# A change to a kernel

A Trainium2 kernel in raw Bass. Each change is traced through the code before it is run; then its result is given, and at the end why.

## The inputs

From the reference program:

~~~python
kernel_name = 'mk_metaformer_d1_conv_nhwc256_r4_1f0901'
~~~

The reference program's inputs, by name, type and shape:

~~~text
x: float32 [1, 128, 32, 64]
L0_conv_protein_pair: float32 [1, 128, 128, 64]
L0_conv_compound_pair: float32 [1, 32, 32, 64]
L0_conv_z_mask: float32 [1, 128, 32, 1]
L0_conv_ln_w: float32 [64]
L0_conv_ln_b: float32 [64]
L0_conv_lnc_w: float32 [32]
L0_conv_lnc_b: float32 [32]
L0_conv_g1_w: float32 [32, 64]
L0_conv_g1_b: float32 [32]
L0_conv_g2_w: float32 [32, 64]
L0_conv_g2_b: float32 [32]
L0_conv_l1_w: float32 [32, 64]
L0_conv_l1_b: float32 [32]
L0_conv_l2_w: float32 [32, 64]
L0_conv_l2_b: float32 [32]
L0_conv_eg_w: float32 [64, 64]
L0_conv_eg_b: float32 [64]
L0_conv_las_w: float32 [64, 32]
L0_conv_las_b: float32 [64]
L0_ffn_W_gat: float32 [64, 16]
L0_ffn_att_src: float32 [4, 4]
L0_ffn_att_dst: float32 [4, 4]
L0_ffn_b_gat: float32 [16]
L0_ffn_ln_gamma: float32 [16]
L0_ffn_ln_beta: float32 [16]
L0_ffn_W1: float32 [4, 64, 128]
L0_ffn_b1: float32 [4, 128]
L0_ffn_W2: float32 [4, 128, 64]
L0_ffn_b2: float32 [4, 64]
L0_ffn_edge_index: int32 [2, 262144]
~~~

## The kernel

This version passes the check below. Parts that the changes do not touch are left out, as marked.

~~~python
from contextlib import ExitStack
import concourse.bass as bass
from concourse import mybir
from concourse.alu_op_type import AluOpType as ALU
F32 = mybir.dt.float32
BF16 = mybir.dt.bfloat16
I32 = mybir.dt.int32
ACT = mybir.ActivationFunctionType
AX = mybir.AxisListType
P = 128
NC = 32
E = 64
C = 32
NODES = P * NC
LAST = NODES - 1
HEADS, EXPERTS = 4, 4
HF = HEADS * EXPERTS
ROW = HF + 2 * HEADS
HIDDEN = 2 * E
EDGES = 262144
EC = EDGES // P
OWNED = NC * NODES
NONE = -1.0e30
CH1, TAKE1 = 128, 24
NCH1 = EC // CH1
W1 = NCH1 * TAKE1
SLOTS = 176
CH2, TAKE2 = 128, 40
Y2 = P * 8
NCH2 = Y2 // CH2
W2 = NCH2 * TAKE2
RPG = 2
FEATS = 8
RPT = P // FEATS
PENALTY = 2.0 ** 17
CH3, TAKE3 = 128, 48
NCH3 = EC // CH3
W3 = NCH3 * TAKE3
OHC = 128
OHB = W3 // OHC
PAIRS = OHC // 2
REP = 32
FIRST_K = 64
PAIRS_F = EXPERTS * 4
WEIGH_FROM, WEIGH_EACH = 12, 16
DSLOT_AT = (7, 9, 10, 20)
MORE_AT = 6
PARTS = (0, 112, 152, SLOTS)
SOMETIMES = (160, 168)
OUT_PARTS = (0, 11, 21, NC)
SCAN_BEFORE = (3, 4, 4)
XT, CT = NC, NC * NC // P
TILES = XT + CT + P
GT = 16
class Tally:
    def __init__(self, sem):
        self.sem, self.n = sem, 0
    def up(self):
        self.n += 1
        return 1
def build(nc, x, pp, comp, zmask, ln_w, ln_b, lnc_w, lnc_b, g1_w, g1_b, g2_w, g2_b, l1_w, l1_b, l2_w, l2_b,
          eg_w, eg_b, las_w, las_b, W_gat, att_src, att_dst, b_gat, gamma, beta, W1_, b1, W2_, b2, edges, out,
          force_general=False):
    ctx = ExitStack()
    def sb(name, shape, dt=F32):
        return ctx.enter_context(nc.sbuf_tensor(name, shape, dt))
    def sem(name):
        return ctx.enter_context(nc.semaphore(name))
    node_rows = nc.dram_tensor("node_rows", (NODES, ROW), F32, kind="Internal").ap()
    slot_rows = nc.dram_tensor("slot_rows", (P * SLOTS, ROW), F32, kind="Internal").ap()
    feat_dram = nc.dram_tensor("feat_dram", (P, FEATS * SLOTS), BF16, kind="Internal").ap()
    state_rows = nc.dram_tensor("state_rows", (NODES, ROW), F32, kind="Internal").ap()
    stage_a = sb("stage_a", [P, 16384])
    stage_b = sb("stage_b", [P, EXPERTS * NC * E])
    stage_c = sb("stage_c", [P, 6400])
    def carve(region, dt=F32):
        at = [0]
        def take(*shape):
            n = 1
            for d in shape:
                n *= d
            words = n if dt == F32 or dt == I32 else n // 2
            ap = region[:, at[0]:at[0] + words]
            at[0] += words
            assert at[0] <= region.shape[1]
            if dt != F32:
                ap = ap.bitcast(dt)
            if len(shape) == 1:
                return ap
            names = "abcd"[:len(shape)]
            sizes = {c: d for c, d in zip(names, shape)}
            return ap.rearrange(f"p ({' '.join(names)}) -> p {' '.join(names)}", **sizes)
        return take
    a1 = carve(stage_a)
    tiles = a1(TILES, E)
    ppc = a1(C, P)
    squares_a = a1(GT * E)
    seg = carve(stage_a, BF16)(NC, SLOTS)
    segd = carve(stage_a[:, NC * SLOTS // 2:])(2, NC, SLOTS)
    onehot = carve(stage_a, BF16)(2, 2, 64, OHC)
    a4 = carve(stage_a, I32)
    gen_dst, gen_src = a4(EC), a4(EC)
    gen_keys, gen_plain = (stage_a[:, n * EC:(n + 1) * EC] for n in (2, 3))
    a5 = carve(stage_a[:, 4 * EC:16384])
    same = a5(P)
    earlier = a5(P)
    others = a5(HEADS, P)
    notsame, first_of = a5(P), a5(P)
    src_row, dst_row, old_row, new_row = a5(ROW), a5(ROW), a5(ROW), a5(ROW)
    payload = a5(HEADS + HF)
    escore, emax, expo = a5(HEADS), a5(HEADS), a5(2, HEADS)
    key1, valid1, dst1, rank1, write1 = (a5(1) for _ in range(5))
    gi = carve(stage_a[:, 16384 - 8:16384], I32)(8)
    yscratch = stage_a[:, TILES * E:TILES * E + EC]
    ktmp, plain_src, plain, dst_next = (stage_b[:, n * EC:(n + 1) * EC] for n in range(4))
    dst_ok = ktmp
    b1_ = carve(stage_b)
    sig = b1_(NC, 2 * E)
    ab = b1_(NC, E)
    abT = b1_(8, P)
    nb = b1_(NC, C)
    ab2 = nb.rearrange("p j c -> p (j c)").rearrange("p (c k) -> p c k", k=NC)
    yexp = carve(stage_b)(EXPERTS, NC, E)
    edst, esrc = stage_c[:, 0:EC].bitcast(I32), stage_c[:, EC:2 * EC].bitcast(I32)
    gath = carve(stage_c)(SLOTS, ROW)
    c1_ = carve(stage_c)
    c1_(4 * RPG * SLOTS)
    coll = c1_(Y2)
    keyi = carve(coll, I32)(5, SLOTS)
    c1b_ = carve(stage_c[:, 4 * RPG * SLOTS + Y2:SLOTS * ROW], BF16)
    feats = c1b_(FEATS, SLOTS)
    turned_feats = c1b_(P // RPT, SLOTS)
    clamped = carve(stage_c[:, SLOTS * ROW:6400])(EC)
    c2_ = carve(stage_c[:, SLOTS * ROW:6400])
    wgt = c2_(HEADS, SLOTS)
    carry = c2_(HEADS, SLOTS)
    c3_ = carve(stage_c[:, SLOTS * ROW:6400])
    agg_in = c3_(NC, ROW)
    fin = c3_(8, NC, HEADS)
    ident = sb("ident", [P, P])
    owner_w = sb("owner_w", [P, RPT, P], BF16)
    row_w = sb("row_w", [P, P], BF16)
    row_block = sb("row_block", [P, RPT])
    coef = sb("coef", [P, 7])
    feat_i = sb("feat_i", [P, 2], I32)
    ones_col = sb("ones_col", [P, P])
    iota_j = sb("iota_j", [P, NC])
    iota_i = sb("iota_i", [P, NC], I32)
    own_i = sb("own_i", [P, 1], I32)
    own = sb("own", [P, 1])
    eps = sb("eps", [P, 2])
    limits = sb("limits", [P, 3])
    zbias = sb("zbias", [3, 4 * E], BF16)
    pbias = sb("pbias", [3, E], BF16)
    cbias = sb("cbias", [3, E], BF16)
    parts = sb("parts", [3, 2, 4 * E], BF16)
    ones_row = sb("ones_row", [3, P], BF16)
    before = sb("before", [P, EXPERTS, EXPERTS])
    w_nat = sb("w_nat", [P, 2 * E])
    eg_nat = sb("eg_nat", [E, 2 * E])
    las_nat = sb("las_nat", [E, 4 * C])
# ... lines 162 to 210 left out
    flag = sb("flag", [P, 1], I32)
    more = sb("more", [P, len(SOMETIMES)])
    more_i = sb("more_i", [P, len(SOMETIMES)], I32)
    present = sb("present", [P, NC])
    per_dst = sb("per_dst", [P, NC])
# ... lines 216 to 232 left out
    bank = [ctx.enter_context(nc.psum_tensor(f"bank{n}", [P, 512], F32)) for n in range(8)]
# ... lines 234 to 253 left out
    x1_ready, xn_centered, xn_squared, xn_sumsq, xn_std, xn_ready, gat_done, rows_ready, rows_stored, last_in = (
        sem(n) for n in ("x1_ready", "xn_centered", "xn_squared", "xn_sumsq", "xn_std", "xn_ready", "gat_done",
                         "rows_ready", "rows_stored", "last_in"))
    keys_ready, keys_counted, feats_ready, feats_stored, feats_in, shown, keys_taken = (
        sem(n) for n in ("keys_ready", "keys_counted", "feats_ready", "feats_stored", "feats_in", "shown",
                         "keys_taken"))
    seg_ready, weighted, dslot_done = sem("seg_ready"), sem("weighted"), sem("dslot_done")
    more_ready, more_summed, more_known, gathered_more, last_gathered = (
        sem(n) for n in ("more_ready", "more_summed", "more_known", "gathered_more", "last_gathered"))
    clamped_parts = sem("clamped_parts")
    numbers, row_weights = sem("numbers"), sem("row_weights")
    missing_ready, missing_summed, flag_ready, idx_ready, tails_ready, head_started = (
        sem(n) for n in ("missing_ready", "missing_summed", "flag_ready", "idx_ready", "tails_ready", "head_started"))
    gathered = [sem(f"gathered{n}") for n in range(len(PARTS) - 1)]
    onehots_ready, hist_used, hist_copied, hist_summed, counting_ready = (
        sem(n) for n in ("onehots_ready", "hist_used", "hist_copied", "hist_summed", "counting_ready"))
# ... lines 270 to 276 left out
    def v3(ap, inner):
        return ap.rearrange("p (a b) -> p a b", b=inner)
    def wide(ap, n):
        return ap.unsqueeze(2).to_broadcast([ap.shape[0], ap.shape[1], n])
    NX, NCP, NPR, NLAS = NC // 2, NC // 8, P // 8, NC // 8
# ... lines 282 to 304 left out
    SHOWS = P // RPG
    def project_bank(n):
        return bank[2 + n % 4 if n < NX else 2 + n % 2]
    EARLY = NX + NCP + 8
    BANK_EVERY, BLOCK_EVERY = 2, 2
    AT_TURN_AB, AT_BLOCKS, AT_SUM, AT_CENTER, AT_SUMSQ, AT_SCALE, AT_TURN_NB = 16, 17, 34, 36, 40, 44, 46
    AT_LAS = (48, 50, 52, 54)
    AT_UPDATE = (50, 52, 54, 56)
    AT_TOKENS, AT_TOKEN_SQUARES = 58, (61, 62)
    AT_TOKEN_SCALE, AT_ROWS = 0, 8
    INDEX_FIRST = 32
    block = ctx.enter_context(nc.Block())
    @block.sync
    def _(sp):
# ... lines 319 to 323 left out
        for n in range(P // GT):
            sp.dma_start(tiles[:, XT + CT + GT * n:XT + CT + GT * (n + 1), :],
                         pp[0, GT * n:GT * (n + 1), :, :].rearrange("i k e -> k i e")).then_inc(pp_in[n], 16)
        for dst, src in loads[len(loads) // 2 + 3:]:
            sp.dma_start(dst, src, allow_slow_non_contiguous=True).then_inc(params_in, 16)
        sp.wait_ge(feats_ready, 1)
        sp.dma_start(feat_dram[:, :], feats.rearrange("p f l -> p (f l)")).then_inc(feats_stored, 16)
# ... lines 331 to 351 left out
        for n, (a, b) in enumerate(zip(OUT_PARTS, OUT_PARTS[1:])):
# ... lines 353 to 356 left out
            sp.dma_start(out[0, :, a:b, :], xin[:, a:b, :]).then_inc(out_stored, 16)
        sp.wait_ge(out_stored, 16 * (len(OUT_PARTS) - 1))
    @block.gpsimd
    def _(pool):
# ... lines 361 to 366 left out
        for dst, src in late_loads:
            g.dma_start(dst, src, allow_slow_non_contiguous=True).then_inc(late_in, 16)
        g.memset(ident[:, :], 0.0).then_inc(pool_, t.up())
        g.memset(ones_col[:, :], 1.0).then_inc(pool_, t.up())
        g.memset(ones_row[:, :], 1.0).then_inc(pool_, t.up())
        g.memset(eps[:, 0:1], 1e-6).then_inc(pool_, t.up())
# ... lines 373 to 403 left out
        def clamped_keys():
            pool.wait_ge(clamped_parts, 1)
            g.tensor_tensor(clamped, clamped, dst_ok, ALU.mult).then_inc(pool_, t.up())
            pool.wait_ge(pool_, t.n)
            g.tensor_tensor(clamped, clamped, dst_next, ALU.mult).then_inc(scratch_free, 1)
        def center(n):
            a, m = groups[n]
            pool.wait_ge(summed, n + 1)
            part = tiles[:, a:a + m, :]
            g.tensor_scalar(tmean[:, a:a + m], tsum[:, a:a + m], 1.0 / E, None, ALU.mult).then_inc(pool_, t.up())
            pool.wait_ge(pool_, t.n)
            g.tensor_tensor(part, xin[:, a:a + m, :] if a < XT else part, wide(tmean[:, a:a + m], E), ALU.subtract) \
                .then_inc(centered, 1)
        def divide(n):
            a, m = groups[n]
            pool.wait_ge(rstd, 1 if a < XT else 2)
            pool.wait_ge(squared, n + 1)
            part = tiles[:, a:a + m, :]
            g.tensor_tensor(part, part, wide(trstd[:, a:a + m], E), ALU.mult).then_inc(normed, 1)
        for which in (range(2), range(2, len(groups))):
            for n in which:
                center(n)
# ... lines 426 to 429 left out
        pool.wait_ge(bank_read, NX)
        pool.wait_ge(params_in, 16 * len(loads))
        g.tensor_tensor(ab2, ab[:, :, C:E].rearrange("p k c -> p c k"), mask[:, :].unsqueeze(1).to_broadcast([P, C, NC]),
                        ALU.mult).then_inc(masked_ab, 1)
# ... lines 434 to 437 left out
        pool.wait_ge(scratch_free, 1)
        g.memset(gath[:, SOMETIMES[0]:SLOTS, :], 0.0).then_inc(pool_, t.up())
        pool.wait_ge(pool_, t.n)
        pool.wait_ge(rows_stored, 16)
        for n, (a, b) in enumerate(zip(PARTS, PARTS[1:])):
            for l in range(a, min(b, SOMETIMES[0])):
                if l in (0, INDEX_FIRST):
                    pool.wait_ge(idx_ready, 1 if l == 0 else 2)
# ... lines 446 to 448 left out
        pool.wait_ge(more_known, 1)
        for n, (a, b) in enumerate(zip(SOMETIMES, SOMETIMES[1:] + (SLOTS,))):
            with pool.If(pool.value_load(more_i[0:1, n:n + 1], min_val=0, max_val=1) > 0):
                for l in range(a, b):
                    g.indirect_dma_start(out=gath[:, l, :], out_offset=None, in_=node_rows[:, :],
                                         in_offset=bass.IndirectOffsetOnAxis(ap=locali[:, 2, l:l + 1], axis=0)) \
                        .then_inc(gathered_more, 16)
                pool.wait_ge(gathered_more, 16 * (b - SOMETIMES[0]))
        pool.sem_inc(last_gathered)
        pool.wait_ge(slots_stored, 16 * (len(PARTS) - 1))
        pool.wait_ge(tails_ready, 1)
        for j in range(NC):
# ... lines 461 to 486 left out
        pool.wait_ge(gate_ready, 1)
        pool.wait_ge(y_copied, PAIRS_F)
        js = slice(OUT_PARTS[-2], NC)
        for e in range(EXPERTS):
# ... lines 491 to 496 left out
    def _(act):
        a_ = nc.scalar
        t = Tally(act_)
        for dst, src in loads[:len(loads) // 2 + 3]:
            act.dma_start(dst, src, allow_slow_non_contiguous=True).then_inc(params_in, 16)
        def square(n):
            a, m = groups[n]
            act.wait_ge(centered, n + 1)
            if n >= 2:
                act.wait_ge(sumsq, n - 1)
            a_.activation(v3(squares[n % 2][:, 0:m * E], E), tiles[:, a:a + m, :], ACT.Square).then_inc(squared, 1)
        def copy_turned(n, dst):
            act.wait_ge(turned, n + 1)
            a_.activation(dst, v3(bank[n % 2][:, :], P), ACT.Copy).then_inc(copied, 1)
        def copy_tile(n):
            if n >= 2:
                act.wait_ge(projected, 4 * (n - 1) if n - 2 < 4 else (NX + NCP if n - 2 == 4 else NX + NCP + n - 6))
            copy_turned(n, tT[:, n % 2])
        def sigmoid(n):
            act.wait_ge(projected, n + 1)
            ps = project_bank(n)
            if n < NX:
                a_.activation(sig[:, 2 * n:2 * n + 2, :], v3(ps[:, 0:6 * E], 3 * E)[:, :, E:3 * E], ACT.Sigmoid) \
                    .then_inc(sigmoided, 1)
            else:
                if n >= NX + 2:
                    act.wait_ge(bank_read, n - 1)
                p_ = C if n < NX + NCP else P
                a_.activation(psig[0:p_, n % 2], v3(ps[0:p_, :], E)[:, :, C:E], ACT.Sigmoid).then_inc(sigmoided, 1)
        act.wait_ge(keys_ready, 1)
        a_.activation(yscratch, work, ACT.Sign, accum_out=counts[:, 0:1]).then_inc(keys_counted, 1)
        act.wait_ge(consts, 1)
        act.wait_ge(edges_in, 32)
        a_.activation(dst_next, edst, ACT.Identity, bias=limits[:, 0:1])
        a_.activation(clamped, esrc, ACT.Sign, bias=limits[:, 1:2]).then_inc(act_, t.up())
        a_.activation(dst_ok, edst, ACT.Sign, bias=limits[:, 2:3], scale=-1.0).then_inc(act_, t.up())
        act.wait_ge(act_, t.n)
        a_.activation(clamped, clamped, ACT.Relu)
        a_.activation(dst_ok, dst_ok, ACT.Relu).then_inc(clamped_parts, 1)
        square(0)
        square(1)
        act.wait_ge(sumsq, 2)
        a_.activation(xr[:, 0], tssq[:, 0:XT], ACT.Sqrt, bias=eps[:, 0:1], scale=1.0 / E).then_inc(std_x, 1)
        act.wait_ge(var2_x, 1)
        a_.activation(xr[:, 3], xr[:, 2], ACT.Sqrt, bias=eps[:, 1:2]).then_inc(std2_x, 1)
        act.wait_ge(scratch_free, 1)
        act.wait_ge(keys_counted, 1)
        a_.activation(yscratch, clamped, ACT.Sign, accum_out=counts[:, 3:4]).then_inc(keys_counted, 1)
        for n in range(2, len(groups)):
            square(n)
            if n == 2:
                copy_tile(0)
                copy_tile(1)
            else:
                if n in (5, 7):
                    copy_tile((n - 1) // 2)
                for m in range(2):
                    sigmoid(2 * (n - 3) + m)
        act.wait_ge(sumsq, len(groups))
        a_.activation(tstd[:, XT:TILES], tssq[:, XT:TILES], ACT.Sqrt, bias=eps[:, 1:2], scale=1.0 / E) \
            .then_inc(std_rest, 1)
        copy_tile(4)
        copy_tile(5)
        def pair_bank(n):
            sigmoid(n)
            k = n - NX - NCP
            if -1 <= k < NPR - 2:
                copy_tile(k + 7)
        for n in range(NX, EARLY):
            pair_bank(n)
        n = 5 + NPR
        for m in range(SHOWS):
            if m % BANK_EVERY == 0 and EARLY + m // BANK_EVERY < NX + NCP + NPR:
                pair_bank(EARLY + m // BANK_EVERY)
            elif m == AT_TURN_AB:
                for b in range(2):
                    copy_turned(n + b, abT[:, 4 * b:4 * b + 4, :])
            elif m == AT_CENTER + 2:
                act.wait_ge(nb_centered, 2)
                a_.activation(squares[0], nb.rearrange("p j c -> p (j c)"), ACT.Square).then_inc(nb_squared, 1)
            elif m == AT_SUMSQ + 2:
                act.wait_ge(nb_sumsq, 1)
                a_.activation(nstat[:, 2], nstat[:, 1], ACT.Sqrt, bias=eps[:, 1:2], scale=1.0 / C).then_inc(nb_std, 1)
            elif m in (AT_TOKENS + 2, AT_TOKENS + 3):
                act.wait_ge(xn_centered, 1)
                b = m - AT_TOKENS - 2
                a_.activation(v3(squares[b], E), xn[:, 16 * b:16 * b + 16, :], ACT.Square).then_inc(xn_squared, 1)
            elif m == AT_TURN_NB + 1:
                act.wait_ge(projected, NX + NCP + NPR)
                for b in range(2):
                    copy_turned(n + 2 + b, tT[:, b])
        act.wait_ge(xn_sumsq, 1)
        a_.activation(nstat[:, 2], nstat[:, 1], ACT.Sqrt, bias=eps[:, 1:2], scale=1.0 / E).then_inc(xn_std, 1)
        for b in range(4):
            copy_turned(n + 4 + b, xnT[:, 4 * b:4 * b + 4, :])
        act.wait_ge(late_in, 16 * len(late_loads))
        act.wait_ge(xn_ready, 1)
        def gelu(k):
            act.wait_ge(hidden_done, k + 1)
            if k >= 2:
                act.wait_ge(y_done, k - 1)
            for q in range(2):
                a_.activation(hids[k % 2][:, q].rearrange("p t n -> p (t n)"), bank[q][:, :], ACT.Gelu,
                              bias=b1s[:, k // 4:k // 4 + 1]).then_inc(gelued, 1)
        def copy_yt(k):
            act.wait_ge(y_done, k + 1)
            if k >= 2:
                act.wait_ge(y_turned, k - 1)
            a_.activation(yt[:, k % 2], bank[2][:, :], ACT.Identity, bias=b2s[:, k // 4:k // 4 + 1]).then_inc(yt_copied, 1)
        def copy_y(k):
            e, b = k // 4, k % 4
            act.wait_ge(y_turned, k + 1)
            a_.activation(yexp[:, e, 8 * b:8 * b + 8, :], v3(bank[3][:, :], E), ACT.Copy).then_inc(y_copied, 1)
        def weigh(h, j):
            if j == 0:
                act.wait_ge(seg_ready, 1)
                if h >= 2:
                    act.wait_ge(dslot_done, h - 1)
            ins = a_.activation(segd[:, h % 2, j, :], seg[:, j, :], ACT.Copy, scale=rows[:, j, HF + HEADS + h:HF + HEADS + h + 1])
            if j == NC - 1:
                ins.then_inc(weighted, 1)
        def exponentials(n):
            a, b = PARTS[n], PARTS[n + 1]
            act.wait_ge(exps_wanted, n + 1)
            for what in (carry, wgt):
                a_.activation(what[:, :, a:b], what[:, :, a:b], ACT.Exp).then_inc(exps_done, 1)
        for k in range(PAIRS_F):
            gelu(k)
            if k >= 1:
                copy_yt(k - 1)
            if k >= 2:
                copy_y(k - 2)
            for n in range((k - WEIGH_FROM) * WEIGH_EACH, (k - WEIGH_FROM + 1) * WEIGH_EACH):
                if n >= 0:
                    weigh(n // NC, n % NC)
        copy_yt(PAIRS_F - 1)
        copy_y(PAIRS_F - 2)
        copy_y(PAIRS_F - 1)
        for n in range((PAIRS_F - WEIGH_FROM) * WEIGH_EACH, HEADS * NC):
            weigh(n // NC, n % NC)
        for n in range(len(PARTS) - 1):
            exponentials(n)
        act.wait_ge(flag_ready, 1)
        with act.If(act.value_load(flag[0:1, 0:1], min_val=0, max_val=1) > 0):
            with act.Fori(0, EC) as step:
                act.wait_ge(gen_exp, step + 1)
                a_.activation(expo, expo, ACT.Exp).then_inc(gen_exped, 1)
        act.wait_ge(fin_wanted, 1)
        a_.activation(fin[:, 0:3], fin[:, 0:3], ACT.Exp).then_inc(fin_done, 1)
        act.wait_ge(fin_wanted, 2)
        a_.activation(nstat[:, 2], nstat[:, 1], ACT.Sqrt, bias=eps[:, 1:2], scale=1.0 / HF).then_inc(fin_done, 1)
        act.wait_ge(fin_wanted, 3)
        a_.activation(fin[:, 3], fin[:, 3], ACT.Exp).then_inc(fin_done, 1)
    @block.tensor
    def _(pe):
        p_ = nc.tensor
        t = Tally(pe_)
        pe.wait_ge(consts, 1)
        pe.wait_ge(params_in, 16 * len(loads))
        p_.transpose(bank[6][:, 0:P], w_nat[:, :], ident[:, :])
        p_.transpose(bank[6][:, P:P + E], eg_nat[:, :], ident[0:E, 0:E])
        p_.transpose(bank[6][:, P + E:P + 2 * E], las_nat[:, :], ident[0:E, 0:E]).then_inc(weights_turned, 1)
        pe.wait_ge(weights_copied, 2)
        p_.matmul(bank[7][0:3, 0:3 * E], affine[0:E, 1:2].to_broadcast([E, 3]), wT[0:E, :], start=True, stop=True)
        p_.matmul(bank[7][0:3, 3 * E:4 * E], affine[0:C, 3:4].to_broadcast([C, 3]), lasT[0:C, :], start=True, stop=True).then_inc(bias_made, 1)
        def turn(n, sources):
            if n >= 2:
                pe.wait_ge(copied, n - 1)
            for m, src in enumerate(sources):
                mm = p_.transpose(bank[n % 2][:, P * m:P * (m + 1)], src, ident[:, :])
            mm.then_inc(turned, 1)
        def turn_tiles(n):
            pe.wait_ge(normed, n // 2 + 1 if n < 4 else (3 if n == 4 else 4 + (n - 5) // 2))
            turn(n, [tiles[:, 8 * n + 2 * m:8 * n + 2 * m + 2, :].rearrange("p t e -> p (t e)") for m in range(4)])
        def project_x(n, b, m):
            if n >= 4:
                pe.wait_ge(bank_read, n - 3)
            ps = project_bank(n)
            p_.matmul(v3(ps[:, 0:6 * E], 3 * E), ones_row[:, :],
                      zbias[:, 0:3 * E].unsqueeze(1).to_broadcast([3, 2, 3 * E]), start=True, stop=False,
                      skip_group_check=True)
            p_.matmul(ps[:, 0:6 * E], tT[:, b, m, :], bdz[:, :, :].rearrange("p a b -> p (a b)"), start=False, stop=True,
                      skip_group_check=True).then_inc(projected, 1)
        def project_comp(n, b, m):
            pe.wait_ge(bank_read, n - 3 if n < NX + 2 else n - 1)
            ps = project_bank(n)
            p_.matmul(v3(ps[0:C, :], E), ones_row[:, 0:C], cbias[:, :].unsqueeze(1).to_broadcast([3, 8, E]),
                      start=True, stop=False, skip_group_check=True)
            for r in range(4):
                mm = p_.matmul(v3(ps[0:C, :], E)[:, r:8:4, :], tT[:, b, m, C * r:C * (r + 1)], bdcp[:, :, :],
                               start=False, stop=True, skip_group_check=True)
            mm.then_inc(projected, 1)
        def project_protein(n, b):
            pe.wait_ge(bank_read, n - 1)
            ps = bank[2 + n % 2]
            p_.matmul(v3(ps[:, :], E), ones_row[:, :], pbias[:, :].unsqueeze(1).to_broadcast([3, 8, E]),
                      start=True, stop=False, skip_group_check=True)
            for m in range(4):
                mm = p_.matmul(ps[:, 2 * E * m:2 * E * (m + 1)], tT[:, b, m, :], bdp[:, :, :].rearrange("p a b -> p (a b)"),
                               start=False, stop=True, skip_group_check=True)
            mm.then_inc(projected, 1)
        turn_tiles(0)
        turn_tiles(1)
        pe.wait_ge(bias_copied, 2)
        for n in range(4):
            pe.wait_ge(copied, n + 1)
            for m in range(4):
                project_x(4 * n + m, n % 2, m)
            if n < 2:
                turn_tiles(n + 2)
        turn_tiles(4)
        turn_tiles(5)
        pe.wait_ge(copied, 5)
        for k in range(NCP):
            project_comp(NX + k, 0, k)
        turn_tiles(6)
        def protein(n):
            k = n - NX - NCP
            pe.wait_ge(copied, k + 6)
            project_protein(n, (k + 1) % 2)
            if k + 7 < 5 + NPR:
                turn_tiles(k + 7)
        for n in range(NX + NCP, EARLY):
            protein(n)
        n = 5 + NPR
        def blocks(g):
            ps = bank[6 + g // 4][:, P * (g % 4):P * (g % 4 + 1)]
            p_.matmul(ps, abT[:, g, :], bdc[:, g].rearrange("p c j -> p (c j)"), start=True, stop=False,
                      skip_group_check=True)
            for c in range(4):
                mm = p_.matmul(ps[:, NC * c:NC * (c + 1)], ppc[:, 4 * g + c, :], ab[:, :, 4 * g + c], start=False,
                               stop=True, skip_group_check=True)
            if g % 4 == 3:
                mm.then_inc(blocks_done, 1)
        def project_last(m):
            if m == 0:
                pe.wait_ge(copied, n + 4)
            k = NX + NCP + NPR + m
            pe.wait_ge(bank_read, k - 1)
            ps = bank[2 + k % 2]
            p_.matmul(v3(ps[:, :], E), ones_row[:, :], zbias[:, 3 * E:4 * E].unsqueeze(1).to_broadcast([3, 8, E]),
                      start=True, stop=False, skip_group_check=True)
            for h in range(2):
                g = 2 * m + h
                mm = p_.matmul(ps[:, 4 * E * h:4 * E * (h + 1)], tT[:, g // 4, g % 4, :],
                               bdlas[:, :, :].rearrange("p a b -> p (a b)"), start=False, stop=True, skip_group_check=True)
            mm.then_inc(projected, 1)
        for m in range(SHOWS):
            if m == 0:
                pe.wait_ge(feats_in, 16)
            if m < 2:
                pe.wait_ge(bank_read, NX - 1 + m)
            else:
                pe.wait_ge(keys_taken, m - 1)
            for r in range(RPG):
                row = RPG * m + r
                ps, keys = bank[4 + m % 2][:, SLOTS * r:SLOTS * (r + 1)], turned_feats[:, row // RPT, :]
                mm = p_.matmul(ps, owner_w[:, row % RPT, :], keys, start=True, stop=True, skip_group_check=True)
            mm.then_inc(shown, 1)
            if m % BANK_EVERY == 0 and EARLY + m // BANK_EVERY < NX + NCP + NPR:
                protein(EARLY + m // BANK_EVERY)
            elif m == AT_TURN_AB - 1:
                pe.wait_ge(masked_ab, 1)
                for b in range(2):
                    turn(n + b, [ab2[:, 4 * g:4 * g + 4, :].rearrange("p c k -> p (c k)")
                                 for g in range(4 * b, 4 * b + 4)])
            elif AT_BLOCKS <= m < AT_BLOCKS + 8 * BLOCK_EVERY and (m - AT_BLOCKS) % BLOCK_EVERY == 0:
                if m == AT_BLOCKS:
                    pe.wait_ge(bdc_ready, 1)
                    pe.wait_ge(masked_ab, 2)
                    pe.wait_ge(bank_read, NX + NCP + NPR)
                    pe.wait_ge(copied, n + 2)
                blocks((m - AT_BLOCKS) // BLOCK_EVERY)
            elif m == AT_TURN_NB:
                pe.wait_ge(nb_ready, 1)
                for b in range(2):
                    turn(n + 2 + b, [nb[:, 4 * g:4 * g + 4, :].rearrange("p j c -> p (j c)")
                                     for g in range(4 * b, 4 * b + 4)])
            elif m in AT_LAS:
                project_last(AT_LAS.index(m))
        for m in range(len(AT_LAS), NLAS):
            project_last(m)
        pe.wait_ge(xn_ready, 1)
        for b in range(4):
            turn(n + 4 + b, [xn[:, 8 * b + 2 * m:8 * b + 2 * m + 2, :].rearrange("p j e -> p (j e)") for m in range(4)])
        pe.wait_ge(late_in, 16 * len(late_loads))
        pe.wait_ge(copied, n + 8)
        pe.wait_ge(nb_centered, 2)
        for u in range(NC // 2):
            mm = p_.matmul(bank[6][:, 2 * HF * u:2 * HF * (u + 1)], xnT[:, u, :], wgat2[:, :, :].rearrange("p q f -> p (q f)"),
                           start=True, stop=True, skip_group_check=True)
        mm.then_inc(gat_done, 1)
        def hidden(k):
            e, b = k // 4, k % 4
            if k >= 1:
                pe.wait_ge(gelued, 2 * k)
            for q in range(2):
                mm = p_.matmul(bank[q][:, :], w1s[E * q:E * (q + 1), e, :],
                               xnT[E * q:E * (q + 1), 4 * b:4 * b + 4, :].rearrange("p t n -> p (t n)"), start=True, stop=True)
            mm.then_inc(hidden_done, 1)
        def expert_out(k):
            if k >= 1:
                pe.wait_ge(yt_copied, k)
            pe.wait_ge(gelued, 2 * k + 2)
            for q in range(2):
                mm = p_.matmul(bank[2][E * q:E * (q + 1), :], w2s[:, k // 4, :],
                               hids[k % 2][:, q].rearrange("p t n -> p (t n)"), start=True, stop=True, skip_group_check=True)
            mm.then_inc(y_done, 1)
        def turn_back(k):
            if k >= 1:
                pe.wait_ge(y_copied, k)
            pe.wait_ge(yt_copied, k + 1)
            for m in range(4):
                mm = p_.transpose(bank[3][:, P * m:P * (m + 1)], yt[:, k % 2, P * m:P * (m + 1)], ident[:, :])
            mm.then_inc(y_turned, 1)
        def histogram(b):
            pe.wait_ge(onehots_ready, b + 1)
            high, low = (onehot[:, b % 2, h].rearrange("p k (a c) -> p (k a) c", a=2) for h in range(2))
            for c in range(PAIRS):
                mm = p_.matmul(pair_ps, high[:, :, c], low[:, :, c], start=(b == 0 and c == 0),
                               stop=(b == OHB - 1 and c == PAIRS - 1))
            mm.then_inc(hist_used, 1)
        pe.wait_ge(bank_read, NX + NCP + NPR + NLAS)
        hidden(0)
        for k in range(PAIRS_F):
            if k < PAIRS_F - 1:
                hidden(k + 1)
            expert_out(k)
            if k >= 1:
                turn_back(k - 1)
        turn_back(PAIRS_F - 1)
        pe.wait_ge(more_ready, 1)
        pe.wait_ge(keys_taken, SHOWS)
        p_.matmul(bank[5][:, 0:len(SOMETIMES)], ones_col[:, :], more[:, :], start=True, stop=True) \
            .then_inc(more_summed, 1)
        for b in range(OHB):
            histogram(b)
        pe.wait_ge(hist_copied, 1)
        p_.matmul(per_key_ps, same_pair[:, :], histo[:, :], start=True, stop=True).then_inc(hist_summed, 1)
        pe.wait_ge(missing_ready, 1)
        pe.wait_ge(more_known, 1)
        p_.matmul(bank[5][:, 0:1], ones_col[:, :], counts[:, 2:3], start=True, stop=False)
        p_.matmul(bank[5][:, 0:1], ones_col[:, :], counts[:, 4:5], start=False, stop=True).then_inc(missing_summed, 1)
        pe.wait_ge(flag_ready, 1)
        with pe.If(pe.value_load(flag[0:1, 0:1], min_val=0, max_val=1) > 0):
            pe.wait_ge(y_copied, PAIRS_F)
            with pe.Fori(0, EC) as step:
                pe.wait_ge(gen_idx, step + 1)
                p_.matmul(bank[0][:, 0:P], dst1.to_broadcast([P, P]), ident[:, :], start=True, stop=True).then_inc(gen_same, 1)
                pe.wait_ge(gen_score, step + 1)
                for h in range(HEADS):
                    mm = p_.matmul(bank[1][:, P * h:P * (h + 1)], escore[:, h:h + 1].to_broadcast([P, P]), ident[:, :],
                                   start=True, stop=True)
                mm.then_inc(gen_others, 1)
                pe.wait_ge(gen_payload, step + 1)
                p_.matmul(bank[2][:, 0:HEADS + HF], same, payload, start=True, stop=True).then_inc(gen_summed, 1)
    @block.vector
    def _(dve):
        v = nc.vector
        t = Tally(vec)
        def total(n):
            a, m = groups[n]
            if n == 0:
                dve.wait_ge(x_in, 16)
            elif n == 2:
                dve.wait_ge(comp_in, 16)
            elif n > 2:
                dve.wait_ge(pp_in[n - 3], 16)
            src = xin[:, a:a + m, :] if a < XT else tiles[:, a:a + m, :]
            v.tensor_reduce(tsum[:, a:a + m], src, AX.X, ALU.add).then_inc(summed, 1)
        def total_sq(n):
            a, m = groups[n]
            dve.wait_ge(squared, n + 1)
            v.tensor_reduce(tssq[:, a:a + m], v3(squares[n % 2][:, 0:m * E], E), AX.X, ALU.add).then_inc(sumsq, 1)
        def settle():
            dve.wait_ge(vec, t.n)
        dve.wait_ge(numbers, 2)
        v.tensor_single_scalar(feat_i[:, 1:2], feat_i[:, 0:1], FEATS - 1, ALU.bitwise_and).then_inc(vec, t.up())
        for part, by, mask_ in ((outer_i, 5, 3), (middle_i, 3, 3), (inner_i, 0, 7)):
            v.tensor_scalar(part, number_i, by, mask_, ALU.arith_shift_right, ALU.bitwise_and).then_inc(vec, t.up())
        settle()
        v.tensor_copy(coef[:, 0:1], feat_i[:, 1:2]).then_inc(vec, t.up())
        v.tensor_single_scalar(odd_i[:, :], feat_i[:, 0:1], 1, ALU.bitwise_and).then_inc(vec, t.up())
        for part, digit, middle in ((outer_f, outer_i, -2.0), (middle_f, middle_i, -2.0), (inner_f, inner_i, -4.0)):
            v.tensor_scalar(part, digit, middle, None, ALU.add).then_inc(vec, t.up())
        settle()
        for n, (number, op, factor) in enumerate(((0.0, ALU.is_equal, -1.0), (1.0, ALU.is_equal, 2.0), (2.0, ALU.is_equal, 2.0),
                                                  (3.0, ALU.is_equal, 2.0), (4.0, ALU.is_equal, -1.0), (4.5, ALU.is_ge, 1.0))):
            v.tensor_scalar(coef[:, n + 1:n + 2], coef[:, 0:1], number, factor, op, ALU.mult).then_inc(vec, t.up())
        v.tensor_copy(odd[:, 1:2], odd_i[:, :]).then_inc(vec, t.up())
        v.tensor_scalar(odd[:, 0:1], odd_i[:, :], 0.5, None, ALU.is_lt).then_inc(vec, t.up())
        for part, square_ in ((outer_f, square_f), (middle_f, square_2), (inner_f, square_3)):
            v.tensor_tensor(square_, part, part, ALU.mult).then_inc(vec, t.up())
        settle()
        v.tensor_scalar(pf, outer_f, coef[:, 2:3], coef[:, 6:7], ALU.mult, ALU.add).then_inc(vec, t.up())
        v.tensor_tensor(square_f, square_f, square_2, ALU.add).then_inc(vec, t.up())
        settle()
        v.scalar_tensor_tensor(pf, middle_f, coef[:, 3:4], pf, ALU.mult, ALU.add).then_inc(vec, t.up())
        v.tensor_tensor(square_f, square_f, square_3, ALU.add).then_inc(vec, t.up())
        settle()
        v.scalar_tensor_tensor(pf, inner_f, coef[:, 4:5], pf, ALU.mult, ALU.add).then_inc(vec, t.up())
        settle()
        v.scalar_tensor_tensor(pf, square_f, coef[:, 5:6], pf, ALU.mult, ALU.add).then_inc(vec, t.up())
        settle()
        v.tensor_scalar(row_w[:, :], pf, coef[:, 1:2], None, ALU.add).then_inc(row_weights, 1)
        dve.wait_ge(edges_in, 32)
        v.tensor_scalar(plain_src, esrc, float(LAST), None, ALU.is_lt).then_inc(vec, t.up())
        v.scalar_tensor_tensor(ktmp, edst, float(NODES), esrc, ALU.mult, ALU.add).then_inc(vec, t.up())
        dve.wait_ge(vec, t.n - 1)
        v.scalar_tensor_tensor(plain, edst, float(NODES), plain_src, ALU.is_lt, ALU.mult).then_inc(vec, t.up())
        settle()
        v.scalar_tensor_tensor(work, ktmp, 1.0, plain, ALU.add, ALU.mult).then_inc(keys_ready, 1)
        total(0)
        total(1)
        def compact(source, dest, width, chunks, take, first=None, between=None, rounds=None):
            for r in rounds or range(take // 8):
                for c in range(chunks):
                    if r:
                        dve.wait_ge(vec, t.n - chunks + 1)
                    v.max(dest[:, take * c + 8 * r:take * c + 8 * r + 8], source[:, width * c:width * (c + 1)]) \
                        .then_inc(vec, t.up())
                if between is not None:
                    between(2 * r)
                if r == 0 and first is not None:
                    first()
                if r < take // 8 - 1:
                    for c in range(chunks):
                        dve.wait_ge(vec, t.n - chunks + 1)
                        part = source[:, width * c:width * (c + 1)]
                        v.match_replace(part, dest[:, take * c + 8 * r:take * c + 8 * r + 8], part, 0.0) \
                            .then_inc(vec, t.up())
                    if between is not None:
                        between(2 * r + 1)
            settle()
        dve.wait_ge(keys_ready, 1)
        compact(work, cand1[:, :], CH1, NCH1, TAKE1, first=lambda: dve.wait_ge(keys_counted, 1))
        total_sq(0)
        total_sq(1)
        dve.wait_ge(std_x, 1)
        v.reciprocal(xr[:, 1], xr[:, 0]).then_inc(vec, t.up())
        settle()
        v.scalar_tensor_tensor(xr[:, 2], tssq[:, 0:XT], 1.0 / E, xr[:, 1], ALU.mult, ALU.mult).then_inc(vec, t.up())
        settle()
        v.tensor_tensor(xr[:, 2], xr[:, 2], xr[:, 1], ALU.mult).then_inc(var2_x, 1)
        dve.wait_ge(std2_x, 1)
# ... lines 942 to 977 left out
        def read_bank(n):
# ... lines 979 to 987 left out
            else:
                m = n - NX - NCP
                v.tensor_tensor(ppc[:, :, 8 * m:8 * m + 8].rearrange("p c i -> p i c"), v3(ps[:, :], E)[:, :, 0:C],
                                psig[:, n % 2], ALU.mult).then_inc(bank_read, 1)
        for n in range(2, len(groups)):
            total(n)
            if n > 3:
                total_sq(n - 2)
            if n > 4:
                read_bank(2 * n - 10)
                read_bank(2 * n - 9)
        total_sq(len(groups) - 2)
        total_sq(len(groups) - 1)
        for n in range(NX - 4, NX):
            read_bank(n)
        dve.wait_ge(std_rest, 1)
        v.reciprocal(trstd[:, XT:TILES], tstd[:, XT:TILES]).then_inc(rstd, 1)
        def merge(source, dest, between):
            for r in range(SLOTS // 8):
                v.max(dest[:, 8 * r:8 * r + 8], source[:, :]).then_inc(vec, t.up())
                settle()
                if r < SLOTS // 8 - 1:
                    v.match_replace(source[:, :], dest[:, 8 * r:8 * r + 8], source[:, :], 0.0).then_inc(vec, t.up())
                between(r)
                settle()
# ... lines 1013 to 1044 left out
        dve.wait_ge(keys_counted, 2)
        dve.wait_ge(normed, len(groups))
        compact(clamped, ccand, CH3, NCH3, TAKE3, rounds=range(1))
        def compound_diagonals():
            dve.wait_ge(bank_read, NX + NCP)
            for c4 in range(4):
                ins = v.tensor_copy(bdc[C * c4:C * (c4 + 1), :, c4, :], cpk[:, :, c4:C:4].rearrange("k j g -> k g j"))
                ins.then_inc(bdc_ready if c4 == 3 else vec, 1)
                if c4 < 3:
                    t.up()
        chan = [bank[6 + b][:, :].rearrange("p (c j) -> p j c", j=NC) for b in range(2)]
        def channel_sums():
            for b in range(2):
                dve.wait_ge(blocks_done, b + 1)
                v.tensor_reduce(nstat[:, b], chan[b], AX.X, ALU.add).then_inc(vec, t.up())
            settle()
            v.tensor_tensor(nstat[:, 0], nstat[:, 0], nstat[:, 1], ALU.add).then_inc(vec, t.up())
        def channel_center():
            settle()
            for b in range(2):
                v.scalar_tensor_tensor(nb[:, :, 16 * b:16 * b + 16], wide(nstat[:, 0], 16), -1.0 / C, chan[b], ALU.mult,
                                       ALU.add).then_inc(nb_centered, 1)
        def channel_squares():
            dve.wait_ge(nb_squared, 1)
            v.tensor_reduce(nstat[:, 1], v3(squares[0], C), AX.X, ALU.add).then_inc(nb_sumsq, 1)
        def channel_scale():
            dve.wait_ge(nb_std, 1)
            v.reciprocal(nstat[:, 3], nstat[:, 2]).then_inc(vec, t.up())
            settle()
            dve.wait_ge(nb_centered, 2)
            v.tensor_tensor(nb, nb, wide(nstat[:, 3], C), ALU.mult).then_inc(nb_ready, 1)
        def update(m):
            if m == 0:
                dve.wait_ge(masked_ab, 3)
            n = NX + NCP + NPR + m
            dve.wait_ge(projected, n + 1)
            js = slice(8 * m, 8 * m + 8)
            v.tensor_tensor(sig[:, js, 0:E], v3(bank[2 + n % 2][:, :], E), sig[:, js, E:2 * E], ALU.mult) \
                .then_inc(bank_read, 1)
            dve.wait_ge(bank_read, n + 1)
            v.tensor_tensor(xin[:, js, :], xin[:, js, :], sig[:, js, 0:E], ALU.add).then_inc(vec, t.up())
        def token_center():
            settle()
            v.tensor_reduce(nstat[:, 0], xin[:, :, :], AX.X, ALU.add).then_inc(vec, t.up())
            settle()
            v.scalar_tensor_tensor(xn[:, :, :], wide(nstat[:, 0], E), -1.0 / E, xin[:, :, :], ALU.mult, ALU.add) \
                .then_inc(xn_centered, 1)
        def token_squares(b):
            dve.wait_ge(xn_squared, b + 1)
            ins = v.tensor_reduce(nstat[:, 1, 16 * b:16 * b + 16], v3(squares[b], E), AX.X, ALU.add)
            ins.then_inc(xn_sumsq if b else vec, 1)
            if not b:
                t.up()
        def token_scale():
            dve.wait_ge(xn_std, 1)
            v.reciprocal(nstat[:, 3], nstat[:, 2]).then_inc(vec, t.up())
            settle()
            dve.wait_ge(xn_centered, 1)
            v.tensor_tensor(xn[:, :, :], xn[:, :, :], wide(nstat[:, 3], E), ALU.mult).then_inc(xn_ready, 1)
        def node_row_parts():
            dve.wait_ge(gat_done, 1)
            v.tensor_copy(rows[:, :, 0:HF], v3(bank[6][:, :], HF)).then_inc(vec, t.up())
            settle()
            for n in range(2):
                v.tensor_tensor(hatt[:, n], rows[:, :, 0:HF], att[:, n, :].unsqueeze(1).to_broadcast([P, NC, HF]), ALU.mult) \
                    .then_inc(vec, t.up())
            settle()
            v.tensor_reduce(rows[:, :, HF:ROW].rearrange("p j (s h) -> p s j h", s=2),
                            hatt.rearrange("p s j (h e) -> p s j h e", h=HEADS), AX.X, ALU.add).then_inc(rows_ready, 1)
        for m in range(SHOWS):
            dve.wait_ge(shown, m + 1)
            for r in range(RPG):
                k = RPG * m + r
                v.max(coll[:, 8 * k:8 * k + 8], bank[4 + m % 2][:, SLOTS * r:SLOTS * (r + 1)]) \
                    .then_inc(*((vec, t.up()) if r < RPG - 1 else (keys_taken, 1)))
            if m % BANK_EVERY == 0 and EARLY + m // BANK_EVERY < NX + NCP + NPR:
                read_bank(EARLY + m // BANK_EVERY)
# ... lines 1122 to 1137 left out
        settle()
        dve.wait_ge(keys_taken, SHOWS)
        def between_rounds(r):
            if r == AT_TOKEN_SCALE:
                token_scale()
            elif r == AT_ROWS:
                node_row_parts()
        compact(coll, cand2[:, :], CH2, NCH2, TAKE2, between=between_rounds)
        def local_index(a, b):
            settle()
            v.tensor_scalar(locali[:, 0, a:b], recv[:, a:b], -1.0, None, ALU.add).then_inc(vec, t.up())
            settle()
            v.tensor_single_scalar(locali[:, 2, a:b], locali[:, 0, a:b], NODES - 1, ALU.bitwise_and).then_inc(idx_ready, 1)
        def between_merges(r):
            if r == INDEX_FIRST // 8:
                local_index(0, INDEX_FIRST)
# ... lines 1154 to 1161 left out
        settle()
        for n, slots in enumerate(SOMETIMES):
            v.tensor_scalar(more[:, n:n + 1], counts[:, 1:2], float(slots), None, ALU.is_gt) \
                .then_inc(*((more_ready, 1) if slots == SOMETIMES[-1] else (vec, t.up())))
        v.tensor_tensor(counts[:, 2:3], counts[:, 0:1], counts[:, 1:2], ALU.subtract).then_inc(vec, t.up())
        dve.wait_ge(keys_counted, 2)
# ... lines 1168 to 1174 left out
        v.tensor_scalar(present[:, :], per_dst[:, :], 0.5, None, ALU.is_gt).then_inc(vec, t.up())
        v.tensor_tensor_scan(upto[:, :], ones_col[:, 0:NC], per_dst[:, :], 0.0, ALU.mult, ALU.add).then_inc(vec, t.up())
        settle()
        v.tensor_tensor(upto[:, :], per_dst[:, :], upto[:, :], ALU.subtract).then_inc(vec, t.up())
# ... lines 1179 to 1191 left out
        def between_sweeps(n):
            if n == MORE_AT:
                dve.wait_ge(more_summed, 1)
                v.tensor_scalar(more_i[:, :], bank[5][:, 0:len(SOMETIMES)], 0.5, None, ALU.is_gt).then_inc(more_known, 1)
            if n in DSLOT_AT:
                h = DSLOT_AT.index(n)
                dve.wait_ge(weighted, h + 1)
                v.tensor_reduce(dslot[:, h], segd[:, h % 2].rearrange("p j l -> p l j"), AX.X, ALU.add) \
                    .then_inc(dslot_done, 1)
# ... lines 1201 to 1208 left out
        for digit, place in zip((hi16, lo16), digit_ps):
            v.tensor_copy(place, digit.bitcast(F32)).then_inc(vec, t.up())
        between_sweeps(DSLOT_AT[-1])
        dve.wait_ge(dslot_done, HEADS)
        settle()
        dve.wait_ge(counting_ready, 1)
        def onehots(b):
            if b >= 2:
                dve.wait_ge(hist_used, b - 1)
            for h, val in enumerate(digit_ps):
                every_k = val.bitcast(BF16)[:, OHC * b:OHC * (b + 1)].rearrange("p (a c) -> p a c", c=REP).unsqueeze(1)
                ins = v.tensor_tensor(onehot[:, b % 2, h].rearrange("p k (a c) -> p k a c", c=REP),
                                      every_k.to_broadcast([P, 64, OHC // REP, REP]),
                                      count_k.unsqueeze(2).to_broadcast([P, 64, OHC // REP, REP]), ALU.is_equal)
            ins.then_inc(onehots_ready, 1)
        def scan_part(n):
            a, b = PARTS[n], PARTS[n + 1]
            length = b - a
            first = 1 if n == 0 else 0
            dve.wait_ge(gathered[n], 16 * (min(b, SOMETIMES[0]) - a))
            if b == SLOTS:
                dve.wait_ge(last_gathered, 1)
# ... lines 1231 to 1262 left out
        for b in range(OHB):
            for n, at in enumerate(SCAN_BEFORE):
                if at == b:
                    scan_part(n)
# ... lines 1267 to 1284 left out
        def own_scores(count):
# ... lines 1286 to 1297 left out
            dve.wait_ge(count.sem, count.n)
        dve.wait_ge(late_in, 16 * len(late_loads))
        v.tensor_scalar(gat_aff[:, 1], gat_aff[:, 1], 1.0 / HEADS, None, ALU.mult).then_inc(vec, t.up())
        v.tensor_reduce(beta_mean[:, :], gat_aff[:, 2].rearrange("p (h e) -> p e h", h=HEADS), AX.X, ALU.add) \
# ... lines 1302 to 1328 left out
                def settled():
                    dve.wait_ge(gen_steps, step * per_step + (base + k.n))
# ... lines 1331 to 1411 left out
        def heads(ap):
            return ap.rearrange("p j (h e) -> p j h e", h=HEADS)
        def per_head(n):
            return fin[:, n].unsqueeze(3).to_broadcast([P, NC, HEADS, EXPERTS])
# ... lines 1416 to 1422 left out
        def every_token(n):
            return gat_aff[:, n, :].unsqueeze(1).to_broadcast([P, NC, HF])
# ... lines 1425 to 1470 left out
        v.tensor_tensor(gate, gate, wide(nstat[:, 3], EXPERTS), ALU.mult).then_inc(gate_ready, 1)
        dve.wait_ge(y_copied, PAIRS_F)
        dve.wait_ge(gate_ready, 1)
        for a, b in zip(OUT_PARTS, OUT_PARTS[1:-1]):
# ... lines 1475 to 1483 left out
NAMES = ["x", "L0_conv_protein_pair", "L0_conv_compound_pair", "L0_conv_z_mask", "L0_conv_ln_w", "L0_conv_ln_b",
# ... lines 1485 to 1489 left out
def program(nc, shapes, **options):
    args = [nc.dram_tensor(f"in_{n}", s, d, kind="ExternalInput").ap() for n, (s, d) in zip(NAMES, shapes)]
    out = nc.dram_tensor("out_0", (1, P, NC, E), F32, kind="ExternalOutput").ap()
    build(nc, *args, out, **options)
def kernel(**inputs):
    import concourse.bacc as bacc
    import numpy as np
    from concourse.bass_utils import run_bass_kernel_spmd
    nc = bacc.Bacc("TRN2", target_bir_lowering=False, num_devices=1)
    arrays = {f"in_{n}": np.ascontiguousarray(inputs[n]) for n in NAMES}
    program(nc, [(a.shape, mybir.dt.from_np(a.dtype)) for a in arrays.values()])
    r = run_bass_kernel_spmd(nc, [arrays], core_ids=[0])
    return r.results[0]["out_0"]
~~~

## The check

Each version is built for the chip and then run in the instruction-level simulator with its race detector on. The run must end, and the outputs must be finite and agree with the reference within bounds. A version can fail by a data race, a semaphore race, a deadlock, NaN or inf, wrong values, a read of memory that it has not written, or a refusal by the build. The simulator fills memory that was never written with NaN and refuses most reads of bytes that still belong to an earlier tile.

## Change 1, to the kernel above

~~~diff
--- before.py
+++ after.py
@@ -42,13 +42,13 @@
 REP = 32
 FIRST_K = 64
 PAIRS_F = EXPERTS * 4
-WEIGH_FROM, WEIGH_EACH = 12, 16
-DSLOT_AT = (7, 9, 10, 20)
+WEIGH_FROM, WEIGH_EACH = 5, 12
+DSLOT_AT = (4, 7, 9, 20)
 MORE_AT = 6
 PARTS = (0, 112, 152, SLOTS)
 SOMETIMES = (160, 168)
 OUT_PARTS = (0, 11, 21, NC)
-SCAN_BEFORE = (3, 4, 4)
+SCAN_BEFORE = (1, 2, 2)
 XT, CT = NC, NC * NC // P
 TILES = XT + CT + P
 GT = 16
@@ -627,7 +627,7 @@
             if k >= 2:
                 copy_y(k - 2)
             for n in range((k - WEIGH_FROM) * WEIGH_EACH, (k - WEIGH_FROM + 1) * WEIGH_EACH):
-                if n >= 0:
+                if 0 <= n < HEADS * NC:
                     weigh(n // NC, n % NC)
         copy_yt(PAIRS_F - 1)
         copy_y(PAIRS_F - 2)
@@ -824,11 +824,12 @@
             expert_out(k)
             if k >= 1:
                 turn_back(k - 1)
+            if k == PAIRS_F // 2:
+                pe.wait_ge(more_ready, 1)
+                pe.wait_ge(keys_taken, SHOWS)
+                p_.matmul(bank[5][:, 0:len(SOMETIMES)], ones_col[:, :], more[:, :], start=True, stop=True) \
+                    .then_inc(more_summed, 1)
         turn_back(PAIRS_F - 1)
-        pe.wait_ge(more_ready, 1)
-        pe.wait_ge(keys_taken, SHOWS)
-        p_.matmul(bank[5][:, 0:len(SOMETIMES)], ones_col[:, :], more[:, :], start=True, stop=True) \
-            .then_inc(more_summed, 1)
         for b in range(OHB):
             histogram(b)
         pe.wait_ge(hist_copied, 1)
~~~

### Trace

1. Hunks in order.
   - `WEIGH_FROM, WEIGH_EACH` go 12, 16 to 5, 12: when ACT writes `segd`; semaphores `seg_ready`, `dslot_done`, `weighted`.
   - `DSLOT_AT` goes (7, 9, 10, 20) to (4, 7, 9, 20): when DVE reads `segd` and writes `dslot`.
   - `SCAN_BEFORE` goes (3, 4, 4) to (1, 2, 2): `scan_part` moves between one-hot batches; `gathered`, `last_gathered`, `exps_wanted`.
   - `if n >= 0` becomes `if 0 <= n < HEADS * NC`.
   - PE's `more` matmul into `bank[5][:, 0:2]`, with its two waits and `more_summed`, moves from after `turn_back(15)` into trip k = 8.

2. Coverage of `weigh`. HEADS * NC = 128. Trip k takes n from 12(k-5): k = 4 gives -12..-1, all refused; k = 5 gives 0..11; k = 7 gives 24..35; k = 10 gives 60..71; k = 15 gives 120..131, where the new guard keeps 120..127. The loop after the trips is `range((PAIRS_F - WEIGH_FROM) * WEIGH_EACH, HEADS * NC)` = range(132, 128), which is empty. Every (h, j) is issued once. Without the guard n = 128 would index head 4; it is refused. `weighted` still reaches 4, at n = 31 (k = 7), 63 (k = 10), 95 (k = 12) and 127 (k = 15).

3. Can ACT and DVE wait on each other over `segd`? `weigh(2, 0)` is n = 64 in k = 10 and waits `dslot_done` 1; `weigh(3, 0)` is n = 96 in k = 13 and waits `dslot_done` 2. DVE's first reduction is at sweep 4, after `weighted` 1, which ACT gives in k = 7. The second is at sweep 7, after `weighted` 2, given by n = 63, just before n = 64. The third is at sweep 9 after `weighted` 3 (n = 95, k = 12), and that head needed only `dslot_done` 1. The last, through `between_sweeps(DSLOT_AT[-1])`, needs n = 127, which needed `dslot_done` 2. No cycle. Buffer 0 is overwritten by head 2 only after reduction 0, buffer 1 by head 3 only after reduction 1, so the two-buffer hazard closes on `act.wait_ge(dslot_done, h - 1)`.

4. Does every reduction run? `compact` calls `between(2 * r)` and, except in the last round, `between(2 * r + 1)`. With TAKE3 = 48 there are six rounds; round 0 runs earlier under `rounds=range(1)` with no callback. If the remaining rounds are 1..5, the callbacks are 2..10, holding 4, 6, 7 and 9. The call itself is left out. The three new entries are smaller than or equal to old ones, and 20 is called explicitly. Entry 4 is in round 2.

5. Can PE's stop at k = 8 deadlock? At k = 8 PE issues `hidden(9)`, `expert_out(8)`, `turn_back(7)`, then waits `more_ready` 1 and `keys_taken` 64. `hidden(9)` needs `gelued` 18, so ACT has issued gelu(8). Before that ACT passed `seg_ready` in k = 5 and `weigh` for h = 0 and the first of h = 1 (n up to 35), with no `dslot_done` wait. `more_ready` comes from DVE after the merges and before sweeps; the printed lines up to it name no expert semaphore. DVE at sweep 4 needs `weighted` 1, which ACT gives in k = 7, needing PE only through `hidden(7)`, `expert_out(6)` and `turn_back(5)`, all issued before the new wait. At sweep 6 DVE waits `more_summed`, needing PE through k = 8; `copy_yt(7)` and `copy_y(6)` precede ACT's k = 8 weighs 36..47. Sweep 7 follows, and ACT k = 10 can proceed. The chain moves forward only.

6. Does ACT's earlier `seg_ready` wait block its producer? The increment is in left-out lines. DVE's printed waits before the sweeps, on keys, tokens, `xn_std` and `gat_done` among others, are all for work before ACT's expert loop. `rows` columns used as `scale` were made by `node_row_parts` during the earlier compaction. No printed line makes `seg` need expert output.

7. Bank 5 for the moved matmul. The prior readers are the `v.max` calls; `pe.wait_ge(keys_taken, SHOWS)` moved together with the matmul. `ones_col` and `more` are SBUF operands with the same shapes, and `more_ready` rides on the last DVE write of `more`. The earlier column is written by the same engine: does `more_ready` cover it? DVE is in order as the Trainium skill's PSUM page states, and this pairing is not altered. The reader waits `more_summed`. The later matmul on `bank[5][:, 0:1]` still waits `more_known`. The experts use banks 0 to 3, so `start=True` on bank 5 clears no open group of theirs; the skill's PSUM page limits that clear to the one bank.

8. `segd` memory. `seg` is stage_a words 0..2815, and `segd` is 2816..14079, over `tiles` (0..10751) and `ppc` (10752..14847). PE reads of tiles and `ppc` precede `hidden(0)` in PE order, and ACT's k = 5 has waited `hidden_done` 6. The Trainium skill's tensor page says matmuls complete in program order, so these reads are over. DVE and pool users of each group of tiles finished before that group's projections. No new overlap is printed.

9. What lost its implied order? Formerly `weighted` 3 (n = 95) came after `copy_y(15)`, so the digit copies to `digit_ps` and the one-hots followed all expert work. Now `weighted` 3 comes in k = 12 and `weighted` 4 in k = 15, before `copy_yt(15)`, `copy_y(14)` and `copy_y(15)`. DVE can write `digit_ps` and `onehot` while banks 0 to 3 are still live. Two questions follow.
   - Is `digit_ps` or `pair_ps` in banks 0 to 3? Their assignment is left out. Banks 4, 6 and 7 have no printed use after the shows and DVE's copy of `bank[6]` into `rows`, and each digit takes 768 bf16 = 384 words, so banks outside the experts' set can hold them. A choice in 0..3 would collide.
   - Do `hids` or `yt` lie in stage_a, all 16384 words of which `onehot` covers? The printed carves of stage_a give neither a place; their definitions are left out.
   
   Nothing printed shows a conflict, but nothing printed closes it either.

10. `yexp` is in stage_b; ACT's late `copy_y` writes overlap in time with DVE's counting. The printed DVE names in stage_b (`ktmp`, `plain_src`, `plain`, `sig`, `ab`, `nb`) are not used in the one-hot loop. The final users still wait `y_copied` 16, and the general path on PE does too.

11. `SCAN_BEFORE`. OHB = 768 / 128 = 6. Part 0 runs before batch 1, parts 1 and 2 before batch 2; each once and in the order 0, 1, 2. `gathered[n]` and `last_gathered` need `more_known`, given at sweep 6, before the one-hots. `exponentials(n)` on ACT follows the last `copy_y(15)`, which needs PE's `turn_back(15)`; that precedes `histogram(0)` and needs no scan. Inside the scan most lines are left out. `wgt` and `carry` alias `clamped` in stage_c from word 4224, and `clamped` has been consumed by the sweeps, whose `compact` ends in `settle()`. `onehots(2)` waits `hist_used` 1, from PE's batch 0, independent of the scan.

12. Weighing. Counts, buffer reuse and the wait graph close. The riskiest new access is the digit and one-hot writing by DVE while the last expert trips run; the printed bank use (experts in 0..3, free banks above) favours safety, with the hidden bank and `hids`/`yt` placement left as the main doubt. If it fails, a data race there comes first, ahead of a deadlock through a hidden `seg_ready` producer. The riskiest printed access, `segd` reuse, closes on `act.wait_ge(dslot_done, h - 1)`. The forecast is a pass.

Verdict before the run: it passes the check (chance of passing: 69 in 100).

### Result

The version passed the check. It also gave the right result on a Trainium2 chip.

## Why change 1 passed

A near version deadlocked:

~~~text
DeadlockException: Deadlock detected!
simulate(): machine quiescent with 37 timeline(s) still parked — deadlock:
  core 0 I-1459: parked on SemWait { wait: SyncWait { sync_type: semaphore, id: 165, ant_name: Some("dslot_done"), wait_mode: sem_ge_imm, wait_value: Some(2), wait_reg: None }, receive_overhead_ns: 8 }
  core 0 I-2370: parked on SemWait { wait: SyncWait { sync_type: semaphore, id: 194, ant_name: Some("gelued"), wait_mode: sem_ge_imm, wait_value: Some(30), wait_reg: None }, receive_overhead_ns: 29 }
[cut]
~~~

From that version to this one:

~~~diff
--- before.py
+++ after.py
@@ -825,9 +825,10 @@
             if k >= 1:
                 turn_back(k - 1)
+            if k == PAIRS_F // 2:
+                pe.wait_ge(more_ready, 1)
+                pe.wait_ge(keys_taken, SHOWS)
+                p_.matmul(bank[5][:, 0:len(SOMETIMES)], ones_col[:, :], more[:, :], start=True, stop=True) \
+                    .then_inc(more_summed, 1)
         turn_back(PAIRS_F - 1)
-        pe.wait_ge(more_ready, 1)
-        pe.wait_ge(keys_taken, SHOWS)
-        p_.matmul(bank[5][:, 0:len(SOMETIMES)], ones_col[:, :], more[:, :], start=True, stop=True) \
-            .then_inc(more_summed, 1)
         for b in range(OHB):
             histogram(b)
~~~

The easiest place to break is a three-engine ring. ACT's `weigh(3, 0)` is n = 96, in trip k = 13, and executes `act.wait_ge(dslot_done, h - 1)` with value 2. DVE's second reduction is at sweep 7. Before it, sweep 6 executes `dve.wait_ge(more_summed, 1)`.

In the near version PE gives `more_summed` only after `turn_back(PAIRS_F - 1)`. PE's trip k = 14 starts with `hidden(15)`, which waits `gelued` 30. ACT stops in k = 13 with `gelued` at 28, because gelu(14) stands behind `weigh(3, 0)`. The message fits: I-1459 is parked on `dslot_done` 2, and I-2370 on `gelued` 30, likely `hidden(15)`. DVE parked on `more_summed` is likely; the message is cut.

Here `if k == PAIRS_F // 2:` issues the matmul in trip 8. PE reaches it with `gelued` 18, which needs no `dslot_done`, so sweeps 6 and 7 proceed. The kernel before the change kept its matmul late safely: with 12 and 16, n = 64 came after ACT's whole expert loop. The rule comes from the code: each engine's queue stops at an unmet wait.

The trace in hindsight. The forecast was right. Step 5 decided it: it followed `more_summed` from trip 8 through sweeps 6 and 7 to ACT's k = 10; step 3 supplied n = 96 in k = 13. The end of step 5 is loose: ACT's k = 10 waits only for `dslot_done` 1, from sweep 4, and sweep 7 itself waits for n = 63 of that trip; what sweep 7 frees is n = 96 in k = 13.

Step 11 is false in "`gathered[n]` and `last_gathered` need `more_known`": Pool's loop over `PARTS` stands before `pool.wait_ge(more_known, 1)`, so only `last_gathered` needs it. The conclusion about order stands.

Steps 4, 6, 9, 10 and 11 rested partly on left-out lines. The result settles for this checker step 9's doubts about `digit_ps`, `pair_ps`, `hids` and `yt`, and step 6's about `seg_ready`. Step 12 ranked step 9's doubt first and a deadlock through `seg_ready` after it; it did not name the ring that the near version actually hit.

To carry over. When work that waits on another engine is moved earlier into a loop, follow each wait round all engines and check that every producer is issued before the trip that would block on it, including a small matmul left behind the loop.
